# A change to a kernel

A Trainium2 kernel in raw Bass. Each change is traced through the code before it is run; then its result is given, and at the end why.

## The inputs

The reference program's inputs, by name, type and shape:

~~~text
x: float32 [6250, 256]
src: int32 [100000]
dst: int32 [100000]
L0_gnn_W: float32 [512, 256]
L0_gnn_b: float32 [256]
L0_mix_t: float32 [4]
L0_mix_w_qkv: float32 [256, 384]
L0_mix_mem_kv: float32 [2, 4, 32, 4]
L0_mix_w_out: float32 [128, 256]
L0_mix_b_out: float32 [256]
L0_mix_g_out: float32 [256]
L0_mix_g_pre: float32 [256]
L0_ffn_Wr: float32 [256, 8]
L0_ffn_br: float32 [8]
L0_ffn_ln_g: float32 [8, 256]
L0_ffn_ln_b: float32 [8, 256]
L0_ffn_W1: float32 [8, 256, 1024]
L0_ffn_b1: float32 [8, 1024]
L0_ffn_W2: float32 [8, 1024, 256]
L0_ffn_b2: float32 [8, 256]
~~~

## The kernel

This version passes the check below. Parts that the changes do not touch are left out, as marked.

~~~python
from contextlib import ExitStack
import concourse.bass as bass
from concourse import mybir
F32 = mybir.dt.float32
BF16 = mybir.dt.bfloat16
F32R = mybir.dt.float32r
I32 = mybir.dt.int32
U32 = mybir.dt.uint32
ALU = mybir.AluOpType
ACT = mybir.ActivationFunctionType
AX = mybir.AxisListType.X
ds = bass.ds
P = 128
N = 6250
D = 256
DC = D // P
NT = (N + P - 1) // P
TAIL = N - (NT - 1) * P
EDGES = 100000
EROWS = 784
EFULL, EREST = EDGES // P, EDGES % P
EJ, EP = 7, EROWS // 7
NOWHERE = 1 << 20
STEPS_J = 7
STEP_BLOCK = 8
S_GROUP = 4
BLOCKS = (EFULL + 1 + (NT - 1) + STEP_BLOCK - 1) // STEP_BLOCK
RT = 6
ACCW = D + 2
# ... lines 30 to 32 left out
SPLITS = 4
KVW = 2 * HID + 2
EXPERTS, HIDDEN = 8, 1024
# ... lines 36 to 38 left out
PAYW = 266
W_AT, ID_AT = D, D + EXPERTS
MOE_TILES = 106
OUT_ROWS = NT * P + P
EPS_LN = 1e-5
# ... lines 44 to 48 left out
    def after(self, ins):
        self.count = self.count + 1
        ins.then_inc(self.sem, 1)
        self.eng.wait_ge(self.sem, self.count)
def until(eng, sem, value):
    if isinstance(value, int) and value <= 0:
        return
    eng.wait_ge(sem, value)
def stand_alone(eng, passed):
    eng.sem_inc(passed, 1)
def repeat(eng, links, body, first, end):
    start = links.count if links else 0
    body(first)
    if end - first <= 1:
        return
    per = (links.count - start) if links else 0
    with eng.Fori(first + 1, end) as i:
        if links:
            links.count = start + (i - first) * per if per else start
        body(i)
    if links:
        links.count = start + (end - first) * per
# ... lines 71 to 81 left out
def build_program(nc, x, src, dst, gnn_W, gnn_b, w_qkv, mem_kv, w_out, b_out, g_out, g_pre,
                  Wr, br, ln_g, ln_b, W1, b1, W2, b2, out):
    ctx = ExitStack()
    with ctx:
        def sb(name, shape, dt=F32):
# ... lines 87 to 93 left out
        def dram(name, shape, dt=F32):
# ... lines 95 to 103 left out
        w2hi_d = dram("w2hi_d", (EXPERTS, P, HC * D))
# ... lines 105 to 107 left out
        w2s, w2s_r = shared("w2s", [P, EXPERTS * HC * D])
        taken = {"a": 0, "b": 0, "c": 0}
        LATE = EXPERTS * HC * D // 2
        def lend(stage, n):
            at = taken[stage]
            taken[stage] += n
            if stage != "a":
                assert at + n <= EXPERTS * HC * D - LATE
                return w2s[:, LATE + at:LATE + at + n]
            if at + n <= LATE:
                return w2s[:, at:at + n]
            at = max(at, LATE)
            taken[stage] = at + n
            at += NT * KVW - LATE
            assert at + n <= EXPERTS * DC * HIDDEN
            return w1s[:, at:at + n]
# ... lines 124 to 149 left out
        acc, acc_r = shared("acc", [P, NT + 1, ACCW])
        acc_flat = acc[:, :, :].rearrange("p t w -> p (t w)")
        edge_tabs, edge_tabs_r = shared("edge_tabs", [P, 2 * P * STEPS_J])
        srcT, dstT = edge_tabs[:, 0:P * STEPS_J].bitcast(I32), edge_tabs[:, P * STEPS_J:2 * P * STEPS_J]
        G = sb("G", [P, STEP_BLOCK, ACCW])
# ... lines 155 to 159 left out
        G_flat = G[:, :, :].rearrange("p k w -> p (k w)")
# ... lines 161 to 173 left out
        ident = sb("ident", [P, P])
        iota = sb("iota", [P, P])
        before = sb("before", [P, P], BF16)
# ... lines 177 to 180 left out
        rdeg = sb("rdeg", [P, NT])
# ... lines 182 to 184 left out
        Wr_s = sb("Wr_s", [P, DC, EXPERTS])
# ... lines 186 to 200 left out
        bg_bc, bo_bc, go_bc, M2, sB = (lend("b", D) for _ in range(5))
        drow_flat = lend("b", P * STEPS_J)[0:1, :]
        acc_at = drow_flat.bitcast(I32)
        cmpb = lend("b", 14 * 32).bitcast(BF16).rearrange("p (j d) -> p j d", j=14)
# ... lines 205 to 214 stand in the diff
            assert moe_at[0] <= (NT + 1) * ACCW
            return flat[:, moe_at[0] - n:moe_at[0]]
        xe = [inacc(PAYW) for _ in range(2)]
        xeT = [inacc(D) for _ in range(2)]
# ... lines 219 to 223 left out
        w2l = [inacc(HC * D, acc_r_flat) for _ in range(2)]
        hhi = [inacc(HIDDEN, acc_r_flat) for _ in range(2)]
        hlo = [S_r[:, :, :, :].rearrange("p a b n -> p (a b n)"), edge_tabs_r[:, 0:HIDDEN]]
# ... lines 227 to 233 stand in the diff
        pm = tiny(1)
        gpre = tiny(DC)
        svals = tiny(STEPS_J)
# ... lines 237 to 240 left out
        idcol = tiny(NT)
# ... lines 242 to 273 left out
        def tiny3(*shape):
            n = 1
            for k in shape:
                n *= k
            k = 0 if used3[0] + n <= D else 1
            used3[k] += n
# ... lines 280 to 290 stand in the diff
        oh1, oh2, wv, wt, rk, pp = (small4[:, k * RT * EXPERTS:(k + 1) * RT * EXPERTS].rearrange("p (t e) -> p t e", e=EXPERTS)
                                    for k in range(6))
        picked = sb("picked", [P, RT, EXPERTS], BF16)
        dcnt = sb("dcnt", [P, EXPERTS])
        bank = [ctx.enter_context(nc.psum_tensor(f"bank{i}", [P, 512], F32)) for i in range(8)]
        names = """consts_pool consts_dve weights_in neigh_in dve_links act_links sort_links edges_written edges_in
            unsorted_mm unsorted_ready edges_kept row_in row_hot row_rank row_pos row_out bases_mm edges_in_again
            sd_ready rstd_ready sel_ready
            cmp_ready counts_ready ecol_ready step_rows_out drow_in steps_in stepsf_ready stepT_ready tables_ready
            s_built p_ready acc_done idx_ready waits_passed
            xa_in kv_mm kv_act kv_dve kmaxT km_ready kmaxrowT kmaxrow_ready mk_exp ek_sub ek_exp ctx_mm
# ... lines 302 to 318 stand in the diff
        s_t = s_d.rearrange("t p d -> p t d")
        bu_t = bu_d.rearrange("t p d -> p t d")
        out_t = out.rearrange("(t p) d -> p t d", p=P)
        def units(body_iter, eng, links):
            repeat(eng, links, body_iter, 0, UN)
        def load_w2(eng, first, end, done):
            for e in range(first, end):
                eng.dma_start(w2s_r[:, e * HC * D:(e + 1) * HC * D].bitcast(F32R), w2hi_d[e]).then_inc(done, 16)
# ... lines 327 to 333 left out
        def _(sp):
# ... lines 335 to 341 left out
            sp.dma_start(x_all[0:TAIL, NT - 1, :], x[(NT - 1) * P:N, :]).then_inc(pair["x_in"][0], 16)
# ... lines 343 to 346 left out
            def store_unit(i, h, t0, nt):
                sp.wait_ge(pair["s_ready"][h], i + 1)
                sp.dma_start(s_t[:, ds(t0, nt), :], ss[h][:, 0:nt, :]).then_inc(pair["s_out"][h], 16)
                sp.wait_ge(pair["xnT_ready"][h], i + 1)
                sp.dma_start(xnT_t[:, ds(t0, nt), :], xnT[h][:, 0:nt, :]).then_inc(pair["xnT_out"][h], 16)
            def store_z(i, h, t0, nt):
                sp.wait_ge(pair["z_ready"][h], i + 1)
                sp.dma_start(z_t[:, ds(t0, nt), :], zs[h][:, 0:nt, :]).then_inc(pair["z_out"][h], 16)
# ... lines 355 to 394 left out
            def store_split(e, q, n):
                sp.wait_ge(s["w2_split"], n + 1)
                for to, frm in ((w2hi_d, w2hi), (w2lo_d, w2lo)):
                    sp.dma_start(to[ds(e, 1), :, q * QW:(q + 1) * QW].rearrange("o p n -> (o p) n"), frm).then_inc(s["w2_out"], 16)
# ... lines 399 to 414 left out
            store_split(EXPERTS - 1, SPLITS - 1, EXPERTS * SPLITS - 1)
            repeat(sp, None, io_b, SPLIT_END + 1, NT - 1)
            io_b(NT - 1, last=True)
            store_b(NT - 1)
# ... lines 419 to 447 stand in the diff
                until(sp, pair["xeT_ready"][h], i)
                sp.dma_start(xe[h][:, :], bucket_d[ds(r, P), :]).then_inc(pair["xe_in"][h], 16)
# ... lines 450 to 459 left out
        def _(pool):
# ... lines 461 to 470 left out
            iota_f(idcol, [[P, NT]], 0, 1).then_inc(s["consts_pool"], 1)
            pool.memset(acc_flat, 0.0).then_inc(s["consts_pool"], 1)
            def add_unit(i, h, t0, nt):
                pool.wait_ge(pair["xn_ready"][h], i + 1)
                until(pool, pair["s_out"][h], 16 * i)
                pool.tensor_tensor(ss[h][:, 0:nt, :], x_all[:, ds(t0, nt), :], xn[h][:, 0:nt, :], ALU.add).then_inc(pair["s_ready"][h], 1)
# ... lines 477 to 479 left out
            def sort_places():
                pool.wait_ge(s["unsorted_ready"], 2)
                with pool.If(pool.value_load(flag[0:1, 0:1], min_val=0, max_val=1) > 0):
                    def place(row):
                        pool.wait_ge(s["row_pos"], row + 1)
                        stand_alone(pool, s["waits_passed"])
                        for k in range(2):
                            pool.indirect_dma_start(out=edges_d.rearrange("r k (e o) -> (r k e) o", o=1),
                                                    out_offset=bass.IndirectOffsetOnAxis(ap=at_i[:, k:k + 1], axis=0),
                                                    in_=edge[:, k:k + 1], in_offset=None).then_inc(s["row_out"], 16)
                    repeat(pool, None, place, 0, EROWS)
                    pool.wait_ge(s["row_out"], 32 * EROWS)
            def step_rows():
                pool.wait_ge(s["ecol_ready"], 1)
                for j in range(STEPS_J):
                    pool.indirect_dma_start(out=steps_e[:, j].rearrange("p k e -> p (k e)"), out_offset=None,
                                            in_=edges_d.rearrange("r k e -> r (k e)"),
                                            in_offset=bass.IndirectOffsetOnAxis(ap=ecol_i[:, j:j + 1], axis=0)
# ... lines 498 to 507 left out
            def copy_idx(b, half):
                pool.tensor_copy(idx[half], srcT[:, ds(STEP_BLOCK * b, STEP_BLOCK)]).then_inc(s["idx_ready"], 1)
            def gather_block(b, half, turn, last=False):
                pool.wait_ge(s["idx_ready"], b + 1)
                for k in range(STEP_BLOCK):
# ... lines 513 to 520 left out
                    pool.indirect_dma_start(out=G_half[half][:, k, 0:D], out_offset=None, in_=z_d[:, :],
                                            in_offset=bass.IndirectOffsetOnAxis(ap=idx[half][:, k:k + 1], axis=0)
                                            ).then_inc(g_in[half][k // S_GROUP], 16)
# ... lines 524 to 529 left out
            gather_block(2, 0, 1)
            with pool.Fori(1, BLOCKS // 2 - 1) as i:
# ... lines 532 to 561 stand in the diff
                if not isinstance(i, int) or i > 0:
                    pool.wait_ge(pair["y_mm"][h], i)
# ... lines 564 to 568 left out
            def add_y(i, h):
# ... lines 570 to 572 left out
                pool.indirect_dma_start(out=out[:, :], out_offset=bass.IndirectOffsetOnAxis(ap=nid[h], axis=0),
                                        in_=ys[h], in_offset=None, compute_op=ALU.add).then_inc(pair["y_add"][h], 16)
# ... lines 575 to 582 left out
        def _(act):
# ... lines 584 to 600 left out
            def unit_sd(i, h, t0, nt):
                act.wait_ge(pair["var_ready"][h], i + 1)
                sd = mean_rstd[:, 1, ds(t0, nt)]
                act.activation(sd, sd, ACT.Sqrt).then_inc(pair["ln_sd"][h], 1)
            def copy_xnT(i, h, nt):
# ... lines 606 to 611 left out
                act.activation(xnT[h][:, 0:n, :], bank[2 * h][:, 0:n * D].rearrange("p (t d) -> p t d", d=D),
                               ACT.Copy).then_inc(pair["xnT_ready"][h], 1)
# ... lines 614 to 661 left out
            act.activation(r16[:, :], t49, ACT.Sqrt).then_inc(s["sd_ready"], 1)
            def kv(t):
                act.wait_ge(s["kv_mm"], t + 1)
                act.activation(kv_all[:, ds(t, 1), 0:2 * HID].rearrange("p o w -> p (o w)"), bank[4][:, 0:2 * HID], ACT.Copy,
                               scale=r16[:, ds(t, 1)]).then_inc(s["kv_act"], 1)
# ... lines 667 to 671 left out
            def exp_k(g, nt=8, rows=P):
                act.wait_ge(s["ek_sub"], g + 1)
                act.activation(ek[0:rows, 0:nt, :], ek[0:rows, 0:nt, :], ACT.Exp).then_inc(s["ek_exp"], 1)
# ... lines 675 to 679 left out
            def norm_o(t):
                act.wait_ge(s["o_evac"], t + 1)
                L.after(act.activation(sqj, o_s, ACT.Square, accum_out=ssB))
                act.activation(nrmB, ssB, ACT.Sqrt).then_inc(s["o_nrm"], 1)
            def copy_qT(t):
                act.wait_ge(s["qT_mm"], t + 1)
                until(act, s["o_mm"], t)
                act.activation(qT_s, bank[6][:, 0:P], ACT.Copy).then_inc(s["qT_sb"], 1)
# ... lines 688 to 691 left out
            def mix_and_fold(t):
# ... lines 693 to 697 left out
                act.activation(w, w, ACT.Copy, scale=lng[:, ds(j, 1)]).then_inc(s["fold_done"], 1)
            exp_q(0)
            copy_qT(0)
            repeat(act, L, mix, 1, 24)
            repeat(act, L, mix_and_fold, 24, 40)
            repeat(act, L, mix, 40, NT)
# ... lines 704 to 710 stand in the diff
                for tt in range(nt):
# ... lines 712 to 747 stand in the diff
                        act.wait_ge(pair["h_mm"][h], 2 * i + c // 4 + 1)
                    if c == 0:
                        until(act, pair["y_mm"][h], i)
                    a = act.activation(hT[h][:, c * P:(c + 1) * P], bank[2 * h + c // 4][:, (c % 4) * P:(c % 4 + 1) * P], ACT.Gelu,
                                       bias=b1c[h][:, c:c + 1])
# ... lines 753 to 759 left out
        def _(dve):
# ... lines 761 to 776 left out
            dve.tensor_scalar(ident[:, :], iota[:, :], pcol, None, ALU.is_equal).then_inc(s["consts_dve"], 1)
# ... lines 778 to 781 left out
            def stats(i, h, t0, nt):
# ... lines 783 to 792 left out
                dve.tensor_scalar(mean_rstd[:, 1, ds(t0, nt)], mv6[:, 0:nt, 1], EPS_LN, None, ALU.add).then_inc(pair["var_ready"][h], 1)
# ... lines 794 to 955 left out
            def walk(i, half, hooks={}):
                _, places = nc.values_load_multi_w_load_instructions(
# ... lines 958 to 984 left out
            dve.tensor_copy(kmaxb, km1.to_broadcast([P, HID])).then_inc(s["km_ready"], 1)
            dve.wait_ge(s["kmaxrowT"], 1)
            L.after(dve.tensor_copy(kmaxrow, bank[6][:, 0:P]))
            dve.tensor_tensor(mkT[:, :], mkT[:, :], kmaxrow[0:MEM], ALU.subtract).then_inc(s["kmaxrow_ready"], 1)
            def sub_k(g, nt=8, rows=P):
                until(dve, s["ctx_mm"], g + 0)
                dve.wait_ge(s["kv_act"], NT)
                dve.tensor_tensor(ek[0:rows, 0:nt, :], kv_all[0:rows, ds(8 * g, nt), 0:HID],
                                  kmaxrow[0:rows].rearrange("p (o d) -> p o d", o=1).to_broadcast([rows, nt, HID]),
                                  ALU.subtract).then_inc(s["ek_sub"], 1)
# ... lines 995 to 999 left out
            dve.scalar_tensor_tensor(out=ctxs, in0=bank[5][:, 0:HID], scalar=rS, in1=headmask,
                                     op0=ALU.mult, op1=ALU.mult).then_inc(s["ctx_ready"], 1)
# ... lines 1002 to 1008 left out
            def b_q1(t):
# ... lines 1010 to 1012 left out
                dve.tensor_tensor(q4, q4, heads(qm), ALU.subtract).then_inc(s["q_sub"], 1)
                until(dve, s["u_out"], 16 * t)
                dve.tensor_tensor(u_s, bank[4][:, HID:HID + D], bg_bc[:, :], ALU.add).then_inc(s["qu_evac"], 1)
            def b_q2(t):
# ... lines 1017 to 1019 left out
                dve.tensor_tensor(q4, q4, heads(rq), ALU.mult).then_inc(s["q_ready"], 1)
            def b_o1(t):
                dve.wait_ge(s["o_mm"], t + 1)
                dve.tensor_tensor(o_s, bank[7][:, 0:D], bo_bc[:, :], ALU.add).then_inc(s["o_evac"], 1)
            def b_o2(t):
# ... lines 1025 to 1030 left out
                dve.tensor_tensor(b_s, o_s, sB[:, :], ALU.add).then_inc(s["bu_ready"], 1)
# ... lines 1032 to 1038 left out
            def b_fold(e, n):
                dve.wait_ge(s["bf_mm"], 2 * e + n + 1)
                c = bacc[0:EXPERTS, n * 512:(n + 1) * 512]
                dve.scalar_tensor_tensor(out=c, in0=bank[5][0:EXPERTS, :], scalar=ident[0:EXPERTS, ds(e, 1)],
                                         in1=c, op0=ALU.mult, op1=ALU.add).then_inc(s["bf_evac"], 1)
# ... lines 1044 to 1066 left out
            for k in range(3):
                to = brows[32 * k:32 * k + EXPERTS, :]
                L.after(dve.tensor_copy(brows[0:EXPERTS, :] if k == 0 else bsplit[0:EXPERTS, :], bres[0:EXPERTS, :]))
                part = brows[0:EXPERTS, :] if k == 0 else bsplit[0:EXPERTS, :]
# ... lines 1071 to 1075 left out
            dve.memset(picked[:, :, :], 0.0).then_inc(s["late_free"], 1)
            blocks(dve, L, lambda i, h, turn: walk(i, h), B0 + NT + 1, BLOCKS)
            dve.wait_ge(s["acc_done"], STEP_BLOCK * BLOCKS)
# ... lines 1079 to 1097 stand in the diff
                for tt in range(nt):
# ... lines 1099 to 1105 stand in the diff
                stand_alone(dve, s["waits_passed"])
# ... lines 1107 to 1127 stand in the diff
                    a = dve.max(mx[:, tt, :], lg[:, tt, :])
                L.after(a)
                stand_alone(dve, s["waits_passed"])
                for tt in range(nt):
                    a = dve.max_index(ix[:, tt, :].bitcast(U32), mx[:, tt, :], lg[:, tt, :])
                L.after(a)
                L.after(dve.tensor_copy(ixf[:, 0:nt, :], ix[:, 0:nt, 0:2].bitcast(U32)))
# ... lines 1135 to 1154 stand in the diff
                                          eoff.rearrange("p (o e) -> p o e", o=1).to_broadcast([P, nt, EXPERTS]), ALU.add))
                dve.tensor_tensor(wv[:, 0:nt, :], rk[:, 0:nt, :], oh1[:, 0:nt, :], ALU.mult)
# ... lines 1157 to 1163 stand in the diff
                L.after(dve.reciprocal(w1[:, 0:nt], w1[:, 0:nt]))
                L.after(dve.tensor_tensor(w2[:, 0:nt], e2[:, 0:nt], w1[:, 0:nt], ALU.mult))
                def per_row(v):
# ... lines 1167 to 1189 stand in the diff
            dve.wait_ge(s["mtab_cnt"], 1)
            L.after(dve.tensor_copy(cf, bank[5][:, 64:64 + EXPERTS]))
            dve.tensor_tensor(padpos_i, padpos, cf, ALU.add)
            L.after(dve.tensor_scalar(ci, cf, float(P - 1), None, ALU.add))
# ... lines 1194 to 1202 left out
            L.after(dve.memset(sel[:, :, :], 0.0))
            for e in range(EXPERTS):
                a = dve.tensor_scalar(sel[0:96, e, :], pm[0:96].to_broadcast([96, P]), float(e), None, ALU.is_equal)
# ... lines 1206 to 1212 stand in the diff
            def first_layer(i, h):
                e = dve.value_load(moetab[0:1, ds(P + 2 * i + h, 1)], min_val=0, max_val=EXPERTS - 1)
                until(dve, pair["h_mm"][h], 2 * i)
# ... lines 1216 to 1219 left out
            def rows(i, h, e):
# ... lines 1221 to 1224 left out
            def weigh(i, h):
# ... lines 1226 to 1228 left out
                dve.tensor_scalar(ys[h], bank[6 + h][:, 0:D], wnow[h][:, 0:1], None, ALU.mult).then_inc(pair["ys_ready"][h], 1)
# ... lines 1230 to 1254 left out
        def _(pe):
# ... lines 1256 to 1313 left out
            def walk(i, half, turn, hooks={}):
                if -1 in hooks:
                    hooks[-1]()
                for k in range(STEP_BLOCK):
                    step = STEP_BLOCK * i + k
                    if k % S_GROUP == 0:
                        pe.wait_ge(g_in[half][k // S_GROUP], 16 * S_GROUP * (turn + 1))
                        pe.wait_ge(s["s_built"], 2 * i + k // S_GROUP + 1)
                    until(pe, s["acc_done"], step - 3)
                    pe.matmul(bank[k % 4][:, 0:ACCW], S_half[half][:, k // S_GROUP, k % S_GROUP, :], G_half[half][:, k, :], start=True, stop=True).then_inc(s["p_ready"], 1)
# ... lines 1324 to 1335 left out
            pe.transpose(bank[6][:, 0:P], kmax, ident[:, :]).then_inc(s["kmaxT"], 1)
            pe.wait_ge(s["km_ready"], 1)
            pe.transpose(bank[6][:, 0:P], kmaxb, ident[:, :]).then_inc(s["kmaxrowT"], 1)
# ... lines 1339 to 1353 left out
            pe.transpose(bank[6][:, 0:P], ctxs, ident[:, :]).then_inc(s["ctxT_mm"], 1)
# ... lines 1355 to 1363 left out
            def turn_q(t):
                pe.wait_ge(s["q_ready"], t + 1)
                pe.transpose(bank[6][:, 0:P], q_s, ident[:, :]).then_inc(s["qT_mm"], 1)
# ... lines 1367 to 1391 left out
            for c in range(HC):
                m = pe.matmul(bank[5][:, c * EXPERTS:(c + 1) * EXPERTS], bacc[0:EXPERTS, c * P:(c + 1) * P], ident[0:EXPERTS, 0:EXPERTS],
                              start=True, stop=True)
# ... lines 1395 to 1415 stand in the diff
                pe.wait_ge(s["pick_ready"], it + 1)
                for tt in range(nt):
                    to = bank[5][:, tt * EXPERTS:(tt + 1) * EXPERTS]
                    pe.matmul(to, before[:, :], picked[:, tt, :], start=True, stop=False)
                    for b in range(tt):
# ... lines 1421 to 1434 stand in the diff
            pe.wait_ge(s["sel_ready"], 1)
            def turn_x(i, h):
                pe.wait_ge(pair["xe_in"][h], 16 * (i + 1))
# ... lines 1438 to 1468 left out
            pe.wait_ge(s["w2_in"], 16 * EXPERTS)
# ... lines 1470 to 1499 left out
~~~

## The check

Each version is built for the chip and then run in the instruction-level simulator with its race detector on. The run must end, and the outputs must be finite and agree with the reference within bounds. A version can fail by a data race, a semaphore race, a deadlock, NaN or inf, wrong values, a read of memory that it has not written, or a refusal by the build. The simulator fills memory that was never written with NaN and refuses most reads of bytes that still belong to an earlier tile.

## Change 1, to the kernel above

~~~diff
--- before.py
+++ after.py
@@ -205,10 +205,9 @@
         sqj = lend("b", D)
         bsplit = lend("b", D // 2).bitcast(BF16)
         bu6 = [lend("c", RT * 2 * D).rearrange("p (t w) -> p t w", w=2 * D) for _ in range(2)]
-        h6 = lend("c", RT * D).rearrange("p (t w) -> p t w", w=D)
-        hT6 = G_flat[:, 0:RT * D].rearrange("p (t w) -> p t w", w=D)
+        xT6 = G_flat[:, 0:RT * D].rearrange("p (t w) -> p t w", w=D)
         squares = S_flat.bitcast(BF16)[:, 0:RT * D].rearrange("p (t w) -> p t w", w=D)
-        pay = edge_tabs[:, 0:RT * PAYW].rearrange("p (t w) -> p t w", w=PAYW)
+        pay = [v.rearrange("p (t w) -> p t w", w=PAYW) for v in (edge_tabs[:, 0:RT * PAYW], lend("c", RT * PAYW))]
         moe_at = [0]
         def inacc(n, flat=acc_flat):
             moe_at[0] += n
@@ -227,7 +226,6 @@
         wnext = [inacc(2) for _ in range(2)]
         wnow = [inacc(2) for _ in range(2)]
         nid = [inacc(2)[:, 0:1].bitcast(I32) for _ in range(2)]
-        pay_last = xe[0].rearrange("p (o w) -> p o w", o=1)
         moetab = inacc(2 * P)[0:1, :].bitcast(I32)
         sel = inacc(EXPERTS * P // 2).bitcast(BF16).rearrange("p (e n) -> p e n", n=P)
         pcol = tiny(1)
@@ -280,11 +278,11 @@
             assert used3[k] <= (D, 2 * P * STEPS_J - RT * PAYW)[k]
             v = small3[k][:, used3[k] - n:used3[k]]
             return v.rearrange("p (a b) -> p a b", b=shape[1]) if len(shape) == 2 else v
-        rn, nrm, ss6, ve, sd, rstd6, t2, sd2, r2, dl, e2, w1, w2 = (tiny3(RT) for _ in range(13))
+        rn, nrm, ss6, ratio, nbias, dl, e2, w1, w2 = (tiny3(RT) for _ in range(9))
+        ve, sd, rsd = (tiny3(RT, 2) for _ in range(3))
         st6, lg, mx, ix = tiny3(RT, 6), tiny3(RT, 8), tiny3(RT, 8), tiny3(RT, 8)
-        mv, ixf, posf, posi_f = tiny3(RT, 2), tiny3(RT, 2), tiny3(RT, 2), tiny3(RT, 2)
-        posi = posi_f.bitcast(I32)
-        posi_last = tiny3(1, 2).bitcast(I32)
+        mv, ixf, posf = tiny3(RT, 2), tiny3(RT, 2), tiny3(RT, 2)
+        posi = [tiny3(RT, 2).bitcast(I32) for _ in range(2)]
         tile_table = tiny3(2).bitcast(I32)
         padrow = G_flat[:, RT * D:RT * D + PAYW]
         small4 = sb("small4", [P, 6 * RT * EXPERTS])
@@ -302,17 +300,19 @@
             ctx_ready ctxT_mm ctxT_ready M2_mm M2_ready
             xb_in sb_in qu_mm qu_evac q_sub q_exp q_ready qT_mm qT_sb o_mm o_evac o_nrm bu_ready bu_out u_out
             w1_in w2raw_in w2_split w2_out bf_mm bf_evac fold_done b1_mm late_free w2_in
-            y_ready nrm_ready ve_ready sd_done h_ready t2_ready sd2_done hT_mm hT_ready
-            lg_mm pick_ready e2_ready rank_mm pay_ready scattered
+            y_ready nrm_ready x1_ready ve_ready sd_done scale_ready pay_x xT_mm xT_ready
+            lg_mm pick_ready e2_ready rank_mm pay_ready
             mtab_cnt mtab_ready mtab_out moetab_in zrows""".split()
         s = {n: sem(n) for n in names}
         pair = {n: [sem(f"{n}{h}") for h in range(2)] for n in (
             "x_in", "var_ready", "ln_sd", "xn_ready", "s_ready", "xnT_mm", "xnT_ready", "z_mm", "z_ready", "z_out", "xnT_out", "s_out",
-            "bu_in", "x1_out",
+            "bu_in", "x1_out", "scattered",
             "xe_in", "xeT_mm", "xeT_ready", "w1c_ready", "h_mm", "gelu", "h_split", "w2l_in", "y_mm", "ys_ready", "y_add")}
         g_in = [[sem(f"g_in{h}{k}") for k in range(STEP_BLOCK // S_GROUP)] for h in range(2)]
         UN = 8
-        SCATTERED = 16 * 2 * NT
+        SCATTERED = [16 * 2 * (1 + RT * UN // 2), 16 * 2 * RT * UN // 2]
+        def part(it, half, nt):
+            return 1 if nt == 1 else 2 * it + half
         x_t = x[0:(NT - 1) * P, :].rearrange("(t p) d -> p t d", p=P)
         z_t = z_d.rearrange("(t p) d -> p t d", p=P)
         xnT_t = xnT_d.rearrange("t p d -> p t d")
@@ -419,29 +419,39 @@
             sp.wait_ge(s["u_out"], 16 * NT)
             sp.wait_ge(s["bu_out"], 16 * NT)
             sp.wait_ge(s["late_free"], 1)
-            def load_u(it, b, turn, nt):
+            def load_u(b, turn, t0, nt=RT):
                 until(sp, pair["x1_out"][b], 16 * turn)
-                sp.dma_start(bu6[b][:, 0:nt, :], bu_t[:, ds(RT * it, nt), :]).then_inc(pair["bu_in"][b], 16)
-            def store_x1(it, b, nt):
-                sp.wait_ge(s["h_ready"], 2 * it + (nt + 2) // 3)
-                sp.dma_start(out_t[:, ds(RT * it, nt), :], bu6[b][:, 0:nt, 0:D]).then_inc(pair["x1_out"][b], 16)
-            def route_io(turn, last=False):
-                load_u(2 * turn + 1, 1, turn, RT)
-                store_x1(2 * turn, 0, RT)
-                load_u(2 * turn + 2, 0, turn + 1, 1 if last else RT)
-                store_x1(2 * turn + 1, 1, RT)
-            load_u(0, 0, 0, RT)
+                sp.dma_start(bu6[b][:, 0:nt, :], bu_t[:, ds(t0, nt), :]).then_inc(pair["bu_in"][b], 16)
+            def store_x1(it, b, t0, nt=RT):
+                sp.wait_ge(s["x1_ready"], it + 1)
+                sp.dma_start(out_t[:, ds(t0, nt), :], bu6[b][:, 0:nt, 0:D]).then_inc(pair["x1_out"][b], 16)
+            def load_next(it, b, turn):
+                sp.wait_ge(s["pay_x"], part(it, 1, RT))
+                load_u(b, turn, RT * it + RT + 1)
+            def route_io(turn):
+                store_x1(2 * turn + 1, 1, 2 * RT * turn + 1)
+                load_next(2 * turn + 1, 1, turn + 1)
+                store_x1(2 * turn + 2, 0, 2 * RT * turn + RT + 1)
+                load_next(2 * turn + 2, 0, turn + 2)
+            load_u(0, 0, 0, 1)
+            load_u(1, 0, 1)
             sp.wait_ge(s["late_free"], 2)
+            store_x1(0, 0, 0, 1)
+            sp.wait_ge(s["pay_x"], 1)
+            load_u(0, 1, RT + 1)
             repeat(sp, None, route_io, 0, UN // 2 - 1)
-            route_io(UN // 2 - 1, True)
-            store_x1(UN, 0, 1)
+            sp.wait_ge(s["w2_out"], 32 * EXPERTS * SPLITS)
+            load_w2(sp, 0, EXPERTS // 2, s["w2_in"])
+            store_x1(UN - 1, 1, RT * (UN - 2) + 1)
+            store_x1(UN, 0, RT * (UN - 1) + 1)
             sp.wait_ge(s["mtab_ready"], 1)
             sp.dma_start(moetab_d.rearrange("k p -> p k"), tile_table,
                          allow_slow_non_contiguous=True).then_inc(s["mtab_out"], 16)
             sp.wait_ge(s["mtab_out"], 16)
             sp.dma_start(moetab[0:1, :], moetab_d.rearrange("(o k) p -> o (k p)", o=1)).then_inc(s["moetab_in"], 16)
             sp.wait_ge(s["zrows"], 16 * (EXPERTS + 2))
-            sp.wait_ge(s["scattered"], SCATTERED)
+            for h in range(2):
+                sp.wait_ge(pair["scattered"][h], SCATTERED[h])
             sp.wait_ge(s["moetab_in"], 16)
             def load_xe(i, h):
                 r = sp.value_load(moetab[0:1, ds(2 * i + h, 1)], min_val=0, max_val=PADROW)
@@ -532,30 +542,30 @@
                 gather_block(2 * i + 1, 1, i)
                 gather_block(2 * i + 2, 0, i + 1)
             gather_block(BLOCKS - 1, 1, BLOCKS // 2 - 1, True)
-            pool.wait_ge(s["w2_out"], 32 * EXPERTS * SPLITS)
-            pool.wait_ge(s["p_ready"], STEP_BLOCK * BLOCKS)
-            load_w2(pool, 0, EXPERTS // 2, s["w2_in"])
-            def scatters(it, nt=RT, rows=P, pay=pay, posi=posi):
+            def scatters(it, b, nt=RT, rows=P):
                 pool.wait_ge(s["pay_ready"], it + 1)
                 stand_alone(pool, s["waits_passed"])
                 for tt in range(nt):
+                    n = rows if tt == nt - 1 else P
                     for c in range(2):
                         pool.indirect_dma_start(out=bucket_d[:, :],
-                                                out_offset=bass.IndirectOffsetOnAxis(ap=posi[0:rows, tt, c:c + 1], axis=0),
-                                                in_=pay[0:rows, tt, :], in_offset=None).then_inc(s["scattered"], 16)
+                                                out_offset=bass.IndirectOffsetOnAxis(ap=posi[b][0:n, tt, c:c + 1], axis=0),
+                                                in_=pay[b][0:n, tt, :], in_offset=None).then_inc(pair["scattered"][b], 16)
+            def scatter_two(turn, rows=P):
+                scatters(2 * turn + 1, 1)
+                scatters(2 * turn + 2, 0, RT, rows)
             pool.wait_ge(s["late_free"], 2)
             pool.dma_start(bucket_d[PADROW:PADROW + P, :], padrow).then_inc(s["zrows"], 16)
             pool.dma_start(out[NT * P:NT * P + P, :], padrow[:, 0:D]).then_inc(s["zrows"], 16)
-            repeat(pool, None, scatters, 0, UN)
-            scatters(UN, 1, TAIL, pay_last, posi_last)
+            scatters(0, 0, 1)
+            repeat(pool, None, scatter_two, 0, UN // 2 - 1)
+            scatter_two(UN // 2 - 1, TAIL)
             pool.wait_ge(s["mtab_ready"], 1)
             for e in range(EXPERTS):
                 pool.indirect_dma_start(out=bucket_d[:, :], out_offset=bass.IndirectOffsetOnAxis(ap=padpos_i[:, e:e + 1], axis=0),
                                         in_=padrow, in_offset=None).then_inc(s["zrows"], 16)
             for h in range(2):
                 pool.wait_ge(pair["x1_out"][h], 16 * (UN // 2 + 1 - h))
-            pool.wait_ge(s["pay_ready"], UN + 1)
-            load_w2(pool, EXPERTS // 2, EXPERTS, s["w2_in"])
             pool.wait_ge(s["zrows"], 16 * (EXPERTS + 2))
             def load_w2l(i, h):
                 e = pool.value_load(moetab[0:1, ds(P + 2 * i + h, 1)], min_val=0, max_val=EXPERTS - 1)
@@ -704,7 +714,7 @@
             norm_o(NT - 1)
             def r_relu(it, b, nt=RT):
                 for first in range(0, nt, 3):
-                    act.wait_ge(s["y_ready"], 2 * it + first // 3 + 1)
+                    act.wait_ge(s["y_ready"], part(it, first // 3, nt))
                     y = bu6[b][:, first:min(first + 3, nt), D:2 * D]
                     a = act.activation(y, y, ACT.Relu)
                 L.after(a)
@@ -712,36 +722,56 @@
                     a = act.activation(squares[:, tt, :], bu6[b][:, tt, D:2 * D], ACT.Square, accum_out=ss6[:, tt:tt + 1])
                 L.after(a)
                 act.activation(nrm[:, 0:nt], ss6[:, 0:nt], ACT.Sqrt).then_inc(s["nrm_ready"], 1)
-            def r_sd(it, nt):
+            def r_sd(it, nt=RT):
                 act.wait_ge(s["ve_ready"], it + 1)
-                act.activation(sd[:, 0:nt], ve[:, 0:nt], ACT.Sqrt).then_inc(s["sd_done"], 1)
-                act.wait_ge(s["t2_ready"], it + 1)
-                act.activation(sd2[:, 0:nt], t2[:, 0:nt], ACT.Sqrt).then_inc(s["sd2_done"], 1)
-            def r_hT(it, nt):
+                act.activation(sd[:, 0:nt, :], ve[:, 0:nt, :], ACT.Sqrt).then_inc(s["sd_done"], 1)
+            def r_pay(it, b, sent, nt=RT):
+                act.wait_ge(s["scale_ready"], it + 1)
+                until(act, pair["scattered"][b], 32 * sent)
+                for tt in range(nt):
+                    a = act.activation(pay[b][:, tt, 0:D], bu6[b][:, tt, 0:D], ACT.Identity, scale=rsd[:, tt, 1:2],
+                                       bias=nbias[:, tt:tt + 1])
+                    if tt % 3 == 2 or tt == nt - 1:
+                        a.then_inc(s["pay_x"], 1)
+            def r_xT(it, nt=RT):
+                until(act, s["lg_mm"], it)
                 for half in range((nt + 2) // 3):
-                    act.wait_ge(s["hT_mm"], 2 * it + half + 1)
+                    act.wait_ge(s["xT_mm"], part(it, half, nt))
                     left = min(nt - 3 * half, 3)
                     if left > 2:
-                        act.activation(hT6[:, 3 * half + 2, :], bank[2 * half + 1][:, 0:D], ACT.Copy)
+                        act.activation(xT6[:, 3 * half + 2, :], bank[2 * half + 1][:, 0:D], ACT.Copy)
                     n = min(left, 2)
-                    act.activation(hT6[:, 3 * half:3 * half + n, :], bank[2 * half][:, 0:n * D].rearrange("p (t d) -> p t d", d=D),
-                                   ACT.Copy).then_inc(s["hT_ready"], 1)
-            def r_e2(it, nt):
+                    act.activation(xT6[:, 3 * half:3 * half + n, :], bank[2 * half][:, 0:n * D].rearrange("p (t d) -> p t d", d=D),
+                                   ACT.Copy).then_inc(s["xT_ready"], 1)
+            def r_e2(it, nt=RT):
                 act.wait_ge(s["pick_ready"], it + 1)
                 act.activation(e2[:, 0:nt], dl[:, 0:nt], ACT.Exp).then_inc(s["e2_ready"], 1)
-            def route(turn, last=False):
-                for b in range(2):
-                    it = 2 * turn + b
-                    r_sd(it, RT)
-                    r_hT(it, RT)
-                    r_relu(it + 1, 1 - b, 1 if last and b else RT)
-                    r_e2(it, RT)
-            r_relu(0, 0)
-            repeat(act, L, route, 0, UN // 2 - 1)
-            route(UN // 2 - 1, True)
-            r_sd(UN, 1)
-            r_hT(UN, 1)
-            r_e2(UN, 1)
+            def route(it, b, sent, before=RT, last=False):
+                r_sd(it)
+                if not last:
+                    r_relu(it + 1, 1 - b)
+                r_e2(it - 1, before)
+                r_pay(it, b, sent)
+                r_xT(it)
+            def route_two(turn, last=False):
+                route(2 * turn + 1, 1, RT * turn, 1 if isinstance(turn, int) and turn == 0 else RT)
+                route(2 * turn + 2, 0, RT * turn + 1, last=last)
+            r_relu(0, 0, 1)
+            r_sd(0, 1)
+            r_relu(1, 1)
+            r_pay(0, 0, 0, 1)
+            r_xT(0, 1)
+            repeat(act, L, route_two, 0, UN // 2 - 1)
+            route_two(UN // 2 - 1, True)
+            r_e2(UN)
+            act.wait_ge(s["w2_out"], 32 * EXPERTS * SPLITS)
+            act.wait_ge(pair["x1_out"][1], 16 * (UN // 2))
+            act.wait_ge(s["pay_x"], part(UN, 1, RT))
+            load_w2(act, 6, 7, s["w2_in"])
+            act.wait_ge(pair["scattered"][1], SCATTERED[1])
+            load_w2(act, 7, 8, s["w2_in"])
+            act.wait_ge(pair["x1_out"][0], 16 * (UN // 2 + 1))
+            load_w2(act, 4, 6, s["w2_in"])
             def gelu(i, h):
                 for c in range(HC):
                     if c % 4 == 0:
@@ -1079,19 +1109,19 @@
             deg = acc[:, 0:NT, D:D + 1].rearrange("p t o -> p (t o)")
             L.after(dve.tensor_scalar(rdeg[:, :], deg, 1.0, None, ALU.max))
             L.after(dve.reciprocal(rdeg[:, :], rdeg[:, :]))
-            for tt in range(RT):
-                dve.memset(pay[:, tt, ID_AT:PAYW], 0.0)
+            for b in range(2):
+                dve.memset(pay[b][:, :, ID_AT:PAYW], 0.0)
             L.after(dve.memset(padrow, 0.0))
             dve.tensor_scalar(padrow[:, ID_AT:ID_AT + 1], pcol, float(NT * P), None, ALU.add).then_inc(s["late_free"], 1)
-            def r_y(it, b, turn, nt=RT):
+            def r_y(b, turn, t0, nt=RT):
                 dve.wait_ge(pair["bu_in"][b], 16 * (turn + 1))
                 for tt in range(nt):
                     y = bu6[b][:, tt, D:2 * D]
-                    a = dve.scalar_tensor_tensor(out=y, in0=acc[:, ds(RT * it + tt, 1), 0:D].rearrange("p o d -> p (o d)"),
-                                                 scalar=rdeg[:, ds(RT * it + tt, 1)], in1=y, op0=ALU.mult, op1=ALU.add)
+                    a = dve.scalar_tensor_tensor(out=y, in0=acc[:, ds(t0 + tt, 1), 0:D].rearrange("p o d -> p (o d)"),
+                                                 scalar=rdeg[:, ds(t0 + tt, 1)], in1=y, op0=ALU.mult, op1=ALU.add)
                     if tt % 3 == 2 or tt == nt - 1:
                         a.then_inc(s["y_ready"], 1)
-            def r_x1(it, b, nt):
+            def r_x1(it, b, nt=RT):
                 dve.wait_ge(s["nrm_ready"], it + 1)
                 L.after(dve.tensor_scalar(rn[:, 0:nt], nrm[:, 0:nt], TINY, None, ALU.max))
                 L.after(dve.reciprocal(rn[:, 0:nt], rn[:, 0:nt]))
@@ -1099,7 +1129,8 @@
                     x1 = bu6[b][:, tt, 0:D]
                     a = dve.scalar_tensor_tensor(out=x1, in0=bu6[b][:, tt, D:2 * D], scalar=rn[:, tt:tt + 1],
                                                  in1=x1, op0=ALU.mult, op1=ALU.add)
-                L.after(a)
+                a.then_inc(s["x1_ready"], 1)
+                dve.wait_ge(s["x1_ready"], it + 1)
                 for tt in range(nt):
                     a = dve.bn_stats(st6[:, tt, :], bu6[b][:, tt, 0:D])
                 L.after(a)
@@ -1107,21 +1138,20 @@
                 for tt in range(nt):
                     a = dve.bn_aggr(mv[:, tt, :], st6[:, tt, :])
                 L.after(a)
-                dve.tensor_scalar(ve[:, 0:nt], mv[:, 0:nt, 1], EPS_LN, None, ALU.add).then_inc(s["ve_ready"], 1)
-            def r_h(it, b, nt):
+                dve.tensor_scalar(ve[:, 0:nt, 0:1], mv[:, 0:nt, 1:2], EPS_LN, None, ALU.add)
+                dve.tensor_scalar(ve[:, 0:nt, 1:2], mv[:, 0:nt, 1:2], 1.0 + EPS_LN, EPS_LN * EPS_LN, ALU.mult, ALU.add
+                                  ).then_inc(s["ve_ready"], 1)
+            def r_scale(it, nt=RT):
                 dve.wait_ge(s["sd_done"], it + 1)
-                L.after(dve.reciprocal(rstd6[:, 0:nt], sd[:, 0:nt]))
-                for tt in range(nt):
-                    a = dve.tensor_scalar(h6[:, tt, :], bu6[b][:, tt, 0:D], mv[:, tt, 0:1], rstd6[:, tt:tt + 1],
-                                          ALU.subtract, ALU.mult)
-                    if tt % 3 == 2 or tt == nt - 1:
-                        a.then_inc(s["h_ready"], 1)
-                L.after(dve.tensor_tensor(t2[:, 0:nt], mv[:, 0:nt, 1], rstd6[:, 0:nt], ALU.mult))
-                L.after(dve.tensor_tensor(t2[:, 0:nt], t2[:, 0:nt], rstd6[:, 0:nt], ALU.mult))
-                dve.tensor_scalar(t2[:, 0:nt], t2[:, 0:nt], EPS_LN, None, ALU.add).then_inc(s["t2_ready"], 1)
-            def r_pick(it, nt, rows):
+                L.after(dve.reciprocal(rsd[:, 0:nt, :], sd[:, 0:nt, :]))
+                dve.tensor_tensor(ratio[:, 0:nt].rearrange("p (t o) -> p t o", o=1), sd[:, 0:nt, 1:2], rsd[:, 0:nt, 0:1], ALU.mult)
+                dve.scalar_tensor_tensor(out=nbias[:, 0:nt].rearrange("p (t o) -> p t o", o=1), in0=mv[:, 0:nt, 0:1], scalar=-1.0,
+                                         in1=rsd[:, 0:nt, 1:2], op0=ALU.mult, op1=ALU.mult).then_inc(s["scale_ready"], 1)
+            def r_pick(it, nt=RT, tail=False):
                 dve.wait_ge(s["lg_mm"], it + 1)
                 L.after(dve.tensor_tensor(lg[:, 0:nt, :], bank[6][:, 0:nt * EXPERTS].rearrange("p (t e) -> p t e", e=EXPERTS),
+                                          ratio[:, 0:nt].rearrange("p (t o) -> p t o", o=1).to_broadcast([P, nt, EXPERTS]), ALU.mult))
+                L.after(dve.tensor_tensor(lg[:, 0:nt, :], lg[:, 0:nt, :],
                                           br_bc.rearrange("p (o e) -> p o e", o=1).to_broadcast([P, nt, EXPERTS]), ALU.add))
                 stand_alone(dve, s["waits_passed"])
                 for tt in range(nt):
@@ -1135,20 +1165,15 @@
                 i8 = iota8.rearrange("p (o e) -> p o e", o=1).to_broadcast([P, nt, EXPERTS])
                 dve.tensor_tensor(oh1[:, 0:nt, :], i8, ixf[:, 0:nt, 0:1].to_broadcast([P, nt, EXPERTS]), ALU.is_equal)
                 L.after(dve.tensor_tensor(oh2[:, 0:nt, :], i8, ixf[:, 0:nt, 1:2].to_broadcast([P, nt, EXPERTS]), ALU.is_equal))
-                if rows < P:
-                    L.after(dve.memset(picked[:, :, :], 0.0))
-                dve.tensor_tensor(picked[0:rows, 0:nt, :], oh1[0:rows, 0:nt, :], oh2[0:rows, 0:nt, :], ALU.add)
+                if tail:
+                    L.after(dve.memset(picked[:, nt - 1, :], 0.0))
+                    dve.tensor_tensor(picked[0:TAIL, nt - 1, :], oh1[0:TAIL, nt - 1, :], oh2[0:TAIL, nt - 1, :], ALU.add)
+                n = nt - 1 if tail else nt
+                dve.tensor_tensor(picked[:, 0:n, :], oh1[:, 0:n, :], oh2[:, 0:n, :], ALU.add)
                 dve.tensor_tensor(dl[:, 0:nt], mx[:, 0:nt, 1], mx[:, 0:nt, 0], ALU.subtract).then_inc(s["pick_ready"], 1)
-            def r_place(it, nt, pay=pay, posi=posi):
-                dve.wait_ge(s["sd2_done"], it + 1)
-                if nt == RT:
-                    until(dve, s["scattered"], 16 * 2 * RT * it)
-                else:
-                    dve.memset(pay[:, 0, ID_AT:PAYW], 0.0)
-                L.after(dve.reciprocal(r2[:, 0:nt], sd2[:, 0:nt]))
-                for tt in range(nt):
-                    dve.tensor_scalar(pay[:, tt, 0:D], h6[:, tt, :], r2[:, tt:tt + 1], None, ALU.mult)
-                dve.tensor_copy(pay[:, 0:nt, ID_AT:ID_AT + 1], idcol[:, ds(RT * it, nt)].rearrange("p (t o) -> p t o", o=1))
+            def r_place(it, b, sent, t0, nt=RT):
+                until(dve, pair["scattered"][b], 32 * sent)
+                dve.tensor_copy(pay[b][:, 0:nt, ID_AT:ID_AT + 1], idcol[:, ds(t0, nt)].rearrange("p (t o) -> p t o", o=1))
                 dve.tensor_reduce(dcnt[:, :], picked[:, 0:nt, :].rearrange("p t e -> p e t"), AX, ALU.add)
                 dve.wait_ge(s["rank_mm"], it + 1)
                 L.after(dve.tensor_tensor(rk[:, 0:nt, :], bank[5][:, 0:nt * EXPERTS].rearrange("p (t e) -> p t e", e=EXPERTS),
@@ -1157,7 +1182,7 @@
                 L.after(dve.tensor_tensor(pp[:, 0:nt, :], rk[:, 0:nt, :], oh2[:, 0:nt, :], ALU.mult))
                 dve.tensor_reduce(posf[:, 0:nt, 0], wv[:, 0:nt, :], AX, ALU.add)
                 L.after(dve.tensor_reduce(posf[:, 0:nt, 1], pp[:, 0:nt, :], AX, ALU.add))
-                dve.tensor_copy(posi[:, 0:nt, :], posf[:, 0:nt, :])
+                dve.tensor_copy(posi[b][:, 0:nt, :], posf[:, 0:nt, :])
                 dve.tensor_tensor(cnt[:, :], cnt[:, :], dcnt[:, :], ALU.add)
                 dve.wait_ge(s["e2_ready"], it + 1)
                 L.after(dve.tensor_scalar(w1[:, 0:nt], e2[:, 0:nt], 1.0, None, ALU.add))
@@ -1167,23 +1192,30 @@
                     return v[:, 0:nt].rearrange("p (t o) -> p t o", o=1).to_broadcast([P, nt, EXPERTS])
                 dve.tensor_tensor(wv[:, 0:nt, :], oh1[:, 0:nt, :], per_row(w1), ALU.mult)
                 L.after(dve.tensor_tensor(wt[:, 0:nt, :], oh2[:, 0:nt, :], per_row(w2), ALU.mult))
-                dve.tensor_tensor(pay[:, 0:nt, W_AT:W_AT + EXPERTS], wv[:, 0:nt, :], wt[:, 0:nt, :], ALU.add).then_inc(s["pay_ready"], 1)
+                dve.tensor_tensor(pay[b][:, 0:nt, W_AT:W_AT + EXPERTS], wv[:, 0:nt, :], wt[:, 0:nt, :], ALU.add).then_inc(s["pay_ready"], 1)
                 dve.wait_ge(s["pay_ready"], it + 1)
-            def route(turn, last=False):
-                for b in range(2):
-                    it = 2 * turn + b
-                    r_x1(it, b, RT)
-                    r_h(it, b, RT)
-                    r_y(it + 1, 1 - b, turn + b, 1 if last and b else RT)
-                    r_pick(it, RT, P)
-                    r_place(it, RT)
-            r_y(0, 0, 0)
-            repeat(dve, L, route, 0, UN // 2 - 1)
-            route(UN // 2 - 1, True)
-            r_x1(UN, 0, 1)
-            r_h(UN, 0, 1)
-            r_pick(UN, 1, TAIL)
-            r_place(UN, 1, pay_last, posi_last)
+            def route(it, b, turn, sent, before=RT, last=False):
+                r_x1(it, b)
+                if not last:
+                    r_y(1 - b, turn, RT * it + 1)
+                r_pick(it - 1, before)
+                r_scale(it)
+                if before == 1:
+                    r_place(0, 0, 0, 0, 1)
+                else:
+                    r_place(it - 1, 1 - b, sent, RT * (it - 1) - RT + 1)
+            def route_two(turn, last=False):
+                first = isinstance(turn, int) and turn == 0
+                route(2 * turn + 1, 1, turn + 1, RT * (turn - 1) + 1, 1 if first else RT)
+                route(2 * turn + 2, 0, turn + 1, RT * turn, last=last)
+            r_y(0, 0, 0, 1)
+            r_x1(0, 0, 1)
+            r_y(1, 0, 1)
+            r_scale(0, 1)
+            repeat(dve, L, route_two, 0, UN // 2 - 1)
+            route_two(UN // 2 - 1, True)
+            r_pick(UN, RT, True)
+            r_place(UN, 0, RT * (UN // 2 - 1) + 1, RT * UN - RT + 1)
             cf, ntf, ce = (rk[:, k, :] for k in range(3))
             ci, dl8, j8 = pp[:, 0, :].bitcast(I32), pp[:, 1, :], pp[:, 2, :]
             rc, ec = ss6[:, 0:1], ss6[:, 1:2]
@@ -1206,7 +1238,8 @@
             a.then_inc(s["sel_ready"], 1)
             dve.wait_ge(s["moetab_in"], 16)
             dve.wait_ge(s["fold_done"], 2 * EXPERTS)
-            dve.wait_ge(s["scattered"], SCATTERED)
+            for h in range(2):
+                dve.wait_ge(pair["scattered"][h], SCATTERED[h])
             def split_h(i, h):
                 dve.wait_ge(pair["gelu"][h], 2 * i + 2)
                 split(dve, L, hhi[h], hlo[h], hT[h]).then_inc(pair["h_split"][h], 1)
@@ -1395,21 +1428,21 @@
             m.then_inc(s["b1_mm"], 1)
             blocks(pe, None, lambda i, h, turn: walk(i, h, turn), B0 + NT + 1, BLOCKS)
             pe.wait_ge(s["acc_done"], STEP_BLOCK * BLOCKS)
-            def r_turn(it, nt=RT):
+            def r_turn(it, b, nt=RT):
                 for half in range((nt + 2) // 3):
-                    pe.wait_ge(s["h_ready"], 2 * it + half + 1)
+                    pe.wait_ge(s["pay_x"], part(it, half, nt))
                     for tt in range(3 * half, min(3 * half + 3, nt)):
                         at = (tt - 3 * half) % 2 * D
                         for c in range(DC):
                             m = pe.transpose(bank[2 * half + (tt - 3 * half) // 2][:, at + c * P:at + (c + 1) * P],
-                                             h6[:, tt, c * P:(c + 1) * P], ident[:, :])
-                    m.then_inc(s["hT_mm"], 1)
+                                             pay[b][:, tt, c * P:(c + 1) * P], ident[:, :])
+                    m.then_inc(s["xT_mm"], 1)
             def r_logits(it, nt=RT):
                 for half in range((nt + 2) // 3):
-                    pe.wait_ge(s["hT_ready"], 2 * it + half + 1)
+                    pe.wait_ge(s["xT_ready"], part(it, half, nt))
                     for tt in range(3 * half, min(3 * half + 3, nt)):
                         for c in range(DC):
-                            m = pe.matmul(bank[6][:, tt * EXPERTS:(tt + 1) * EXPERTS], hT6[:, tt, c * P:(c + 1) * P], Wr_s[:, c, :],
+                            m = pe.matmul(bank[6][:, tt * EXPERTS:(tt + 1) * EXPERTS], xT6[:, tt, c * P:(c + 1) * P], Wr_s[:, c, :],
                                           start=(c == 0), stop=(c == DC - 1))
                 m.then_inc(s["lg_mm"], 1)
             def r_rank(it, nt=RT):
@@ -1421,14 +1454,17 @@
                         pe.matmul(to, ones_b[:, :], picked[:, b, :], start=False, stop=False)
                     m = pe.matmul(to, ones_b[:, :], cnt[:, :], start=False, stop=True)
                 m.then_inc(s["rank_mm"], 1)
-            def route(it):
-                r_turn(it)
+            def route(it, b, before=RT):
+                r_rank(it - 1, before)
+                r_turn(it, b)
                 r_logits(it)
-                r_rank(it)
-            repeat(pe, None, route, 0, UN)
-            r_turn(UN, 1)
-            r_logits(UN, 1)
-            r_rank(UN, 1)
+            def route_two(turn):
+                route(2 * turn + 1, 1, 1 if isinstance(turn, int) and turn == 0 else RT)
+                route(2 * turn + 2, 0)
+            r_turn(0, 0, 1)
+            r_logits(0, 1)
+            repeat(pe, None, route_two, 0, UN // 2)
+            r_rank(UN)
             pe.wait_ge(s["pay_ready"], UN + 1)
             pe.matmul(bank[5][:, 64:64 + EXPERTS], ones_b[:, :], cnt[:, :], start=True, stop=True).then_inc(s["mtab_cnt"], 1)
             pe.wait_ge(s["moetab_in"], 16)
~~~

### Trace

**Step 1. Inventory, in diff order.**
- Buffers: `h6` goes. `hT6` becomes `xT6` in `G_flat`. `pay` becomes two buffers, `edge_tabs[:, 0:1596]` and `lend("c", 1596)`. `pay_last` and `posi_last` go.
- Small tiles: `ratio` and `nbias` are new, `ve`, `sd`, `rsd` become `[6,2]`, and `posi` is doubled.
- Semaphores: `x1_ready`, `scale_ready`, `pay_x`, `xT_mm`, `xT_ready` are new. `scattered` becomes a pair, with a `SCATTERED` list and `part()`.
- SP: `load_u`, `store_x1`, `load_next`, `route_io` are rewritten, and SP loads w2 experts 0..3.
- Pool: scatters use per-buffer `posi`, `pay` and semaphore. Its w2 loads go.
- ACT: `r_sd`, `r_pay`, `r_xT`, `route`, then w2 loads 6, 7, 4..5.
- DVE: `r_y`, `r_x1`, `r_scale`, `r_pick`, `r_place` are skewed by one iteration.
- PE: `r_rank(it - 1)` precedes `r_turn(it)`. Banks 0..3, 5 and 6 are used.

**Step 2. Shapes and space.** NT = 49 = 1 + 6*8. Iteration 0 has one tile; iteration k starts at 6(k-1)+1, so iteration 8 covers 43..48, and its last tile has TAIL = 106 rows. Stage "c" holds 6144 + 1596 = 7740 words of 8192 in the printed lends. Assuming the omitted start of `used3` is zero, first-fit `tiny3` puts 54+36+36+48+48 = 222, then mv 234, ixf 246, `tile_table` 248 in the first area. The other area gets ix 48, posf 60, posi 84, under 196. That fits.

**Step 3. Do the half counts match?** `part` gives 1 for iteration 0, then 2 and 3, and finally 16 and 17. `r_y`, `r_pay`, `r_xT` and `r_turn` each increment once for one tile and twice for six. The counts agree.

**Step 4. SP and the bu6 reuse.** Buffer 1 carries iterations 1,3,5,7; buffer 0 carries 0,2,4,6,8. At turn 0, `load_next(1,1,1)` waits for `pay_x` 3 and `x1_out[1]` 16, then loads tile 13, iteration 3. Turn 2 loads iterations 7 and 8 at tiles 37 and 43. DVE's `16 * (turn + 1)` with turn argument 1 wants 32 on `bu_in[0]` for iteration 2, which is its second load. `pay_x` also implies that `bn_stats` has finished, through `scale_ready`. `load_u(1,0,1)` now precedes `late_free` 2. The stage "b" users beyond word 3072 are partly left out, so nothing is concluded from that.

**Step 5. Scatter counts.** Buffer 0 sends 1+24 = 25 tiles, 800; buffer 1 sends 24, 768. `r_pay` at iteration 2 waits for 32*1, at 3 for 32*6, at 8 for 32*19. `r_place(7)` waits for 32*18 on buffer 1, and `r_place(8)` for 32*19 on buffer 0. All name exactly the earlier scatters of that buffer, so `pay` and `posi` are free when rewritten.

**Step 6. Is there a cycle?** `r_pay(it)` needs `r_scale(it)`, which follows `r_pick(it-1)`, which needs logits of it-1, made from the previous ACT route. `r_relu(it+1)` needs a load gated by `pay_x` of it-1, already produced. PE's `r_rank(it-1)` needs only `pick_ready` it. No cycle appears. The repeated bodies have equal `L.after` counts for one and six tiles, because `L.after(a)` stands outside the tile loops. `per` is therefore right.

**Step 7. PSUM and PE.** Bank 6 is rewritten by `r_logits(it)` after `r_rank(it-1)` waited for `pick_ready`, so DVE's read is over. Bank 5 at `r_rank(it)` follows `pick_ready` it+1, and DVE's `r_place(it-1)` precedes that pick. Banks 0..3 are protected because `r_logits` waits for both `xT_ready` halves. `xT6` is protected by `until(act, s["lg_mm"], it)`. Accumulation groups are opened one after another, so a cleared bank bit harms no open group.

**Step 8. Arithmetic.** `sd[1]` = sqrt(var(1+eps)+eps²), the combined scale of the two normalisations. `ratio` = sd1/sd0 turns the payload logits back into those of h. `nbias` = -mean*rsd1 is right for `Identity`.

**Step 9. w2 loads.** Expert 6 is words 12288..14336, inside `bu6[1]`. It waits for `x1_out[1]` 64 and `pay_x` 17. Expert 7 starts at 14336 over `pay[1]` and waits for 768. Experts 4 and 5 wait for `x1_out[0]` 80. Total on `w2_in`: 8 loads, 128.

**Step 10. Same-engine reads on DVE after the removals.** The old `r_place` began with `L.after(dve.reciprocal(r2...))`, which was also a completion wait between the `picked` writes and `tensor_reduce(dcnt, picked)`. It is gone. What stands there now?
- In the loop, `r_pick(it-1)` is followed by `r_scale(it)`, whose `L.after(dve.reciprocal(rsd...))` waits for a later DVE instruction. `picked` is covered, and so is `ratio`, through the L waits in `r_place`.
- After the loop stands `r_pick(UN, RT, True)` and directly `r_place(UN, 0, ...)`. The queue holds: memset of `picked[:, 5, :]` with an L wait, the 0:106 add into `picked[.., 5, :]`, the add into `picked[:, 0:5, :]`, then `dl` with `pick_ready`. Next come the wait on `scattered[0]` >= 608, `tensor_copy` into `pay[0]`, and `tensor_reduce(dcnt, picked[:, 0:6, :])`.

Does any wait there imply the adds completed? `scattered[0]` 608 comes from iterations 0..6, all before these adds. DVE never waits for `pick_ready`, and the wait on `rank_mm` 9, which would imply it, comes after the reduce. So `picked` is read with no semaphore behind its two writers.

**Step 11. Does engine order serve as the wait?** The Trainium skill's VectorE page says the DRAIN does not make a same-engine read-after-write safe, and that a semaphore is how the compiler treats it. It also measures one intervening op as enough on silicon, and here `dl` and the copy intervene, so values would probably be right. The check runs a race detector, however, and the printed DVE code puts an `L.after` or another completion wait before such dependent reads. The unordered pair is the same on every schedule.

**Step 12. Weighing.** Counts, banks, buffers, values and progress close on the printed lines. The remaining fault is the final `r_pick` to `r_place` pair on `picked`, whose guard left with the `r2` reciprocal. The forecast is a report of a data race on `picked` in the DVE stream near the end of routing. The doubt is whether the detector counts engine order with intervening instructions as enough.

Verdict before the run: it fails with a data race (chance of passing: 23 in 100).

### Result

The version was refused by the build.

~~~text
ValueError: only gpsimd can initiate dmas that cast (dtypes that differ, or float32r to float32r), but attempted to cast in_=AP(tensor=DRamTensorHandle(name='w2hi_d', shape=VecI64([8, 128, 2048]), dtype=dt.float32, base_partition=0, manual_sbuf_range=None, manual_base_name=None, donated_from=None), offset=0, ap=[[2048, 128], [1, 2048]], const_val=None, runtime_checks=(), dep_tracking_offset=None) to out=AP(tensor=SBTensorHandle(name='w2s', shape=VecI64([128, 16384]), dtype=dt.float32r, base_partition=0, manual_sbuf_range=None, manual_base_name=None, donated_from=None), offset=0, ap=[[16384, 128], [1, 2048]], const_val=None, runtime_checks=(), dep_tracking_offset=None)
  line 1533, in kernel: build_program(nc, *args, out)
  line 333, in build_program: @block.sync
  line 444, in _: load_w2(sp, 0, EXPERTS // 2, s["w2_in"])
  line 326, in load_w2: eng.dma_start(w2s_r[:, e * HC * D:(e + 1) * HC * D].bitcast(F32R), w2hi_d[e]).then_inc(done, 16)
~~~

## Trying a fix

The message refuses `load_w2(sp, 0, EXPERTS // 2, s["w2_in"])`: `w2hi_d` is float32, and `out` is 2048 words of `w2s` as float32r, made by `.bitcast(F32R)`. That counts as a cast, and the Trainium skill's DMA page gives casting to GpSimd alone. The old calls passed `pool`; the change passes `sp`, and `act` three times, which is the same slip. The repair issues all eight loads from Pool and keeps float32r and the count of 128. Experts 0 to 3 go before the last `scatter_two`, after `w2_out`; 4 to 7 follow Pool's `x1_out` waits plus 768 on `scattered[1]`. The `pay_ready` 9 already awaited implies `pay_x` 17. Separately, step 10's unguarded `picked` would show next, so its last add receives an `L.after`.

~~~diff
--- before.py
+++ after.py
@@ -441,6 +441,4 @@
             load_u(0, 1, RT + 1)
             repeat(sp, None, route_io, 0, UN // 2 - 1)
-            sp.wait_ge(s["w2_out"], 32 * EXPERTS * SPLITS)
-            load_w2(sp, 0, EXPERTS // 2, s["w2_in"])
             store_x1(UN - 1, 1, RT * (UN - 2) + 1)
             store_x1(UN, 0, RT * (UN - 1) + 1)
@@ -560,4 +558,6 @@
             scatters(0, 0, 1)
             repeat(pool, None, scatter_two, 0, UN // 2 - 1)
+            pool.wait_ge(s["w2_out"], 32 * EXPERTS * SPLITS)
+            load_w2(pool, 0, EXPERTS // 2, s["w2_in"])
             scatter_two(UN // 2 - 1, TAIL)
             pool.wait_ge(s["mtab_ready"], 1)
@@ -567,4 +567,6 @@
             for h in range(2):
                 pool.wait_ge(pair["x1_out"][h], 16 * (UN // 2 + 1 - h))
+            pool.wait_ge(pair["scattered"][1], SCATTERED[1])
+            load_w2(pool, EXPERTS // 2, EXPERTS, s["w2_in"])
             pool.wait_ge(s["zrows"], 16 * (EXPERTS + 2))
             def load_w2l(i, h):
@@ -765,12 +767,4 @@
             route_two(UN // 2 - 1, True)
             r_e2(UN)
-            act.wait_ge(s["w2_out"], 32 * EXPERTS * SPLITS)
-            act.wait_ge(pair["x1_out"][1], 16 * (UN // 2))
-            act.wait_ge(s["pay_x"], part(UN, 1, RT))
-            load_w2(act, 6, 7, s["w2_in"])
-            act.wait_ge(pair["scattered"][1], SCATTERED[1])
-            load_w2(act, 7, 8, s["w2_in"])
-            act.wait_ge(pair["x1_out"][0], 16 * (UN // 2 + 1))
-            load_w2(act, 4, 6, s["w2_in"])
             def gelu(i, h):
                 for c in range(HC):
@@ -1170,5 +1164,5 @@
                     dve.tensor_tensor(picked[0:TAIL, nt - 1, :], oh1[0:TAIL, nt - 1, :], oh2[0:TAIL, nt - 1, :], ALU.add)
                 n = nt - 1 if tail else nt
-                dve.tensor_tensor(picked[:, 0:n, :], oh1[:, 0:n, :], oh2[:, 0:n, :], ALU.add)
+                L.after(dve.tensor_tensor(picked[:, 0:n, :], oh1[:, 0:n, :], oh2[:, 0:n, :], ALU.add))
                 dve.tensor_tensor(dl[:, 0:nt], mx[:, 0:nt, 1], mx[:, 0:nt, 0], ALU.subtract).then_inc(s["pick_ready"], 1)
             def r_place(it, b, sent, t0, nt=RT):
~~~

Every `load_w2` call now names Pool, as in the passing kernel, so the cast is allowed; eight loads still give 128. The added `L.after` occurs once per routing iteration, so `repeat` keeps equal counts. Pool's new waits depend on earlier work, so no cycle is expected. The main risk is a fault hidden behind the build error: `load_u(1, 0, 1)` fills `bu6[1]` before `late_free` 2, where left-out stage "b" buffers may still be in use. A pass is slightly favoured. Chance of passing: 58 in 100.

The patched version passed the check.

The run confirms the refusal's cure: all eight loads pass from Pool. Given up is issuing them on SP and ACT; expert 6 now also waits for 768 on `scattered[1]`, experts 6 and 7 for `x1_out[0]`, and experts 4 to 7 for `mtab_ready` on Pool's queue. Experts 4 and 5 already followed ACT's wait for 768. That step 10's pair "would show next" is not shown: no run had these loads without the added `L.after`, and the patched version was not run on a chip. The forecast's risk about stage "b" rested on left-out lines.

## Why change 1 failed

The deciding rule stands in the message itself: "only gpsimd can initiate dmas that cast (dtypes that differ, or float32r to float32r)". The Trainium skill's DMA page agrees that a cast is SWDGE only and that a float32r destination always casts.

Before the change the helper line was the same, and its caller protected it by passing `pool`. The build stopped at the SP call, so the refusal of the three ACT calls was not run.

On a chip. The build refuses this version, so no program exists and nothing reaches a chip.

The trace in hindsight. Step 9 went wrong by omission: it checks waits and the total of 128 and never asks whether the new issuing engine may run the transfer. Step 1 had already recorded that Pool's loads go and that SP and ACT load w2. The printed helper, read with the cast rule, would have given the refusal.

Steps 10 to 12 put the `picked` pair first, though a build refusal precedes any race detector. The failing version's race was never run, and the patched version passed with a guard added, so whether the detector would have objected stays open. Step 5 has the right count of 19 tiles on `scattered[0]`, but step 10 says that 608 "comes from iterations 0..6". It comes from iterations 0, 2, 4 and 6; the conclusion that this precedes the adds still holds.

To carry over. When a change moves a DMA from Pool to the SP or ACT queue, compare the dtypes of source and destination inside the helper that issues it. Where the two differ, or the destination is float32r, the DMA casts and must be issued from Pool.
